# A change to a kernel

A Trainium2 kernel in raw Bass. Each change is traced through the code before it is run; then its result is given, and at the end why.

## The inputs

The reference program's inputs, by name, type and shape:

~~~text
x: float32 [128, 128, 128]
adj: float32 [128, 128, 128]
nodemask: float32 [128, 128]
L0_gnn_W1: float32 [5, 128, 256]
L0_gnn_b1: float32 [5, 256]
L0_gnn_W2: float32 [5, 256, 128]
L0_gnn_b2: float32 [5, 128]
L0_gnn_fusion_w: float32 [5]
L0_ffn_Wg: float32 [8, 128]
L0_ffn_bg: float32 [8]
L0_ffn_W1: float32 [8, 512, 128]
L0_ffn_b1: float32 [8, 512]
L0_ffn_W2: float32 [8, 128, 512]
L0_ffn_b2: float32 [8, 128]
L1_gnn_W: float32 [128, 128]
L1_gnn_b: float32 [128]
L1_ffn_sW1: float32 [128, 128]
L1_ffn_sb1: float32 [128]
L1_ffn_sW2: float32 [128, 128]
L1_ffn_sb2: float32 [128]
L1_ffn_sW3: float32 [128, 128]
L1_ffn_sb3: float32 [128]
L1_ffn_eW1: float32 [4, 128, 128]
L1_ffn_eb1: float32 [4, 128]
L1_ffn_eW2: float32 [4, 128, 64]
L1_ffn_eb2: float32 [4, 64]
L1_ffn_eW3: float32 [4, 64, 128]
L1_ffn_eb3: float32 [4, 128]
L1_ffn_gW: float32 [128, 4]
L1_ffn_gb: float32 [4]
~~~

## The kernel

This version passes the check below. Parts that the changes do not touch are left out, as marked.

~~~python
import numpy as np
import concourse.bass as bass
from concourse import mybir
from contextlib import ExitStack
F32 = mybir.dt.float32
F16 = mybir.dt.float16
F32R = mybir.dt.float32r
I32 = mybir.dt.int32
U16 = mybir.dt.uint16
ALU = mybir.AluOpType
ACT = mybir.ActivationFunctionType
AX = mybir.AxisListType
P = 128
B = 128
N = P
D = P
R = 4
W = R * P
# ... lines 19 to 24 left out
GR = sum(GN)
NG = max(GN)
NGB = sum(GB)
GHID = 256
E0 = 8
H0 = 512
HC = H0 // P
TILE = 512
# ... lines 33 to 41 stand in the diff
E1 = 4
KV = 97
GA = 4
GWID = GHID + 2 * D + 2 + D
BIG = -3.0e38
CODE = 1024
def consts():
    i = np.arange(P)
    ident = np.eye(P, dtype=np.float32)
    sel = np.zeros((2 * GR, 2 * 32), np.float32)
# ... lines 52 to 54 left out
                sel[2 * GOFF[g] + h * GN[g] + n, 32 * h + node] = 1
    before = (i[:, None] < i[None, :]).astype(np.float32)
    b8 = (np.arange(E0)[None, :] < np.arange(E0)[:, None]).astype(np.float32)
    cf = np.concatenate([
        ident,
        np.broadcast_to(np.arange(E0, 0, -1, dtype=np.float32), (P, E0)),
        np.broadcast_to(b8.reshape(1, -1), (P, E0 * E0)),
        np.broadcast_to(np.arange(P, dtype=np.float32), (P, P)),
# ... lines 63 to 68 stand in the diff
        np.broadcast_to(np.arange(P, dtype=np.float32), (P, P)),
        np.broadcast_to(np.arange(NCOL, dtype=np.float32), (P, NCOL)),
    ], axis=1).astype(np.float16)
    selp = np.zeros((2 * R * E1, R, 2, P), np.float32)
    for k in range(R):
        for e in range(E1):
            selp[k * E1 + e::R * E1, k, e // 2, (e % 2) * 64:(e % 2) * 64 + 64] = 1
# ... lines 76 to 88 stand in the diff
    top = ExitStack()
    with top:
        def alloc(ctx, name, shape, dt=F32):
            return ctx.enter_context(nc.sbuf_tensor(name, shape, dt))
        def bank(ctx, name, shape, dt=F32):
            return ctx.enter_context(nc.psum_tensor(name, shape, dt))
        def sem(name):
            return top.enter_context(nc.semaphore(name))
# ... lines 97 to 120 left out
        cf = alloc(top, "cf", [P, CF_W])
        ch = alloc(top, "ch", [P, CH_W], F16)
        mhalf = alloc(top, "mhalf", [P, 2 * R])
        ident = cf[:, CF_ID:CF_ID + P]
        pos_i = alloc(top, "pos_i", [P, 2, B], I32)
        prob = alloc(top, "prob", [P, 2, B])
        dis = alloc(top, "dis", [P, B])
        ids = alloc(top, "ids", [P, NCOL], I32)
# ... lines 129 to 149 left out
        mask = [alloc(lgp, f"mask{k}", [P, B, E0]) for k in range(2)]
        mb = alloc(lgp, "mb", [P, B, E0], F16)
# ... lines 152 to 162 left out
        with ExitStack() as ctx:
            RG = 2 * R
# ... lines 165 to 207 left out
            xl = [alloc(ctx, f"xl{p}", [P, RG, D]) for p in range(2)]
            xt = alloc(ctx, "gxt", [P, 2, W])
            p_y = bank(ctx, "p_y", [P, R, D])
            p_z = bank(ctx, "p_z", [P, R, D])
            p_h = [bank(ctx, f"p_h{c}", [P, W]) for c in range(2)]
# ... lines 213 to 241 left out
            h_done = sem("g_h_done")
# ... lines 243 to 258 left out
            xl_ready = sem("r_xl_ready")
# ... lines 260 to 271 left out
            with nc.Block() as block:
                @block.sync
                def _(sp):
# ... lines 275 to 277 left out
                    def store(j):
                        g, b = order[j]
                        rows = GPT[g] * GN[g]
                        dst = c_d[g][b * R * rows:(b + 1) * R * rows, :].rearrange("(k r) d -> r k d", r=rows)
                        sp.wait_ge(orl_ready, j + 1)
                        sp.dma_start(dst, orl[j % 2][0:rows, :, :]).then_inc(rows_stored[j % 2], 16)
# ... lines 284 to 298 left out
                    def store_normalised(i):
                        sp.wait_ge(xl_ready, 2 * i + 2)
                        sp.dma_start(xln_d.rearrange("(b n) d -> n b d", n=N)[:, RG * i:RG * i + RG, :],
                                     xl[i % 2][:, :, :]).then_inc(xln_stored[i % 2], 16)
                    load(0)
                    sp.dma_start(cf[:, CF_ID:CF_ID + P], cf_d[:, CF_ID:CF_ID + P]).then_inc(id_loaded, 16)
                    sp.dma_start(fw[:, :], fus).then_inc(c_loaded, 16)
                    load(1)
                    sp.dma_start(cf[:, CF_ID + P:CF_W], cf_d[:, CF_ID + P:CF_W]).then_inc(rest_loaded, 16)
                    for t in TURNS:
# ... lines 309 to 331 left out
                        if t == 1:
                            sp.dma_start(ch[:, :], ch_d).then_inc(ch_loaded, 16)
# ... lines 334 to 341 left out
                def _(pool):
# ... lines 343 to 357 left out
                    def roots(b):
                        if b >= 2:
                            pool.wait_ge(xl_ready, 2 * b - 2)
# ... lines 361 to 390 left out
                def _(act):
                    for p in range(2):
                        act.sem_inc(rows_stored[p], 1)
# ... lines 394 to 400 left out
                    for t in TURNS:
# ... lines 402 to 404 left out
                        if third:
                            act.wait_ge(xln_stored[b % 2], 16 * (b // 2) + 1)
                            act.wait_ge(gnb_ready, b + 1)
                            for k in range(RG):
                                ins = nc.scalar.activation(xl[b % 2][:, k, :], xtok[:, RG * b + k, :], ACT.Identity,
                                                           scale=groot[b % 2][:, k:k + 1],
                                                           bias=gnb[b % 2][:, k:k + 1])
                                if k % R == R - 1:
                                    ins.then_inc(xl_ready, 1)
# ... lines 414 to 417 left out
                        if first:
                            act.wait_ge(xsb_ready, t + 1)
                            for k in range(R):
                                last = nc.scalar.activation(xs[p][:, k, :], xg[p][:, k, :], ACT.Identity,
                                                            scale=dsc[p][:, k:k + 1], bias=xsb[p][:, k:k + 1])
# ... lines 423 to 425 left out
                        if middle:
                            for c in range(2):
                                act.wait_ge(h_done, 2 * t + c - 1)
                                nc.scalar.activation(ht[:, c, :], p_h[c][:, :], ACT.Relu,
                                                     bias=wj[1 - p][:, GHID + 2 * D + c:GHID + 2 * D + c + 1])\
# ... lines 431 to 433 left out
                        if back:
                            act.wait_ge(os_ready, t)
                            act.wait_ge(rows_stored[p], 16 * (t // 2) - 15)
                            nc.scalar.activation(orl[p][:, :, :], os_[p][:, :, :], ACT.Relu).then_inc(orl_ready, 1)
                @block.tensor
                def _(pe):
                    def turn_rows(b, h):
                        pe.wait_ge(xl_ready, 2 * b + h + 1)
# ... lines 442 to 448 left out
                    for t in TURNS:
# ... lines 450 to 511 left out
                        if middle:
                            pe.wait_ge(w_got[q], 16 * ((t - 1) // 2) + 16)
                            pe.wait_ge(yt_ready, t)
                            for c in range(2):
                                nc.tensor.matmul(p_h[c][:, :], wj[q][:, c * P:(c + 1) * P], yt[:, :],
                                                 start=True, stop=True).then_inc(h_done, 1)
# ... lines 518 to 520 left out
                def _(dve):
                    nc.vector.memset(ones[:, :], 1.0).then_inc(set_, 1)
                    dve.sem_inc(os_ready, 1)
                    def fusion():
                        dve.wait_ge(c_loaded, 16)
                        nc.vector.reduce_max(fm[:, 0:1], fw[:, :], AX.X).then_inc(fus_s, 1)
                        dve.wait_ge(fus_s, 1)
                        nc.vector.tensor_scalar(fe[:, :], fw[:, :], fm[:, 0:1], None, ALU.subtract).then_inc(fus_s, 1)
                        dve.wait_ge(fus_exp, 1)
                        nc.vector.reduce_sum(fm[:, 1:2], fe[:, :], AX.X).then_inc(fus_s, 1)
# ... lines 531 to 533 left out
                        nc.vector.tensor_scalar(fw[:, :], fe[:, :], fm[:, 2:3], None, ALU.mult).then_inc(fus_s, 1)
# ... lines 535 to 540 left out
                    dve.sem_inc(lg_ready, 1)
# ... lines 542 to 547 left out
                    for t in TURNS:
# ... lines 549 to 557 left out
                        def step(ins):
                            ins.then_inc(tk, 1)
# ... lines 560 to 597 left out
                        if middle:
                            dve.wait_ge(y_done, t)
                            nc.vector.tensor_tensor(ys[:, :, :], p_y[:, :, :],
                                                    dinv[(t - 1) % GA][:, :].unsqueeze(2).to_broadcast([P, R, D]),
                                                    ALU.mult).then_inc(ys_ready, 1)
# ... lines 603 to 618 left out
                        if middle:
# ... lines 620 to 624 left out
                            nc.vector.tensor_scalar(b2w[q][:, :], wj[q][:, GWID - D:GWID], wb[:, jw:jw + 1],
                                                    None, ALU.mult).then_inc(b2_s, 1)
                        if first:
# ... lines 628 to 635 left out
                            nc.vector.scalar_tensor_tensor(xsb[p][:, :], mv[p][:, :, 0], -1.0, dsc[p][:, :],
                                                           ALU.mult, ALU.mult).then_inc(xsb_ready, 1)
                            dve.sem_inc(dinv_s, 1)
                        if back:
                            dve.wait_ge(z_done, t - 1)
                            nc.vector.tensor_tensor(zs[:, :, :], p_z[:, :, :],
                                                    dinv[(t - 2) % GA][:, :].unsqueeze(2).to_broadcast([P, R, D]),
                                                    ALU.mult).then_inc(zs_ready, 1)
# ... lines 644 to 660 left out
                        if search:
# ... lines 662 to 667 left out
                            step(same(wd[:, :, :], lt, tv[1]))
                        if back:
                            dve.wait_ge(o_done, t - 1)
                            dve.wait_ge(b2_s, t - 1)
                            for k in range(R):
                                last = nc.vector.scalar_tensor_tensor(os_[p][:, k, :], p_z[:, k, :],
                                                                      wdi[p][:, k:k + 1], b2w[p][:, :],
                                                                      ALU.mult, ALU.add)
                            last.then_inc(os_ready, 1)
                        if search:
                            after(8)
                            step(nc.vector.tensor_tensor(wd[:, :, :], wd[:, :, :], pri, ALU.mult))
                            nc.vector.tensor_tensor(dif[:, RG * c:RG * c + RG], tv[1][:, :], tv[0][:, :],
                                                    ALU.subtract)
                            after(9)
                            step(largest(tv[2], wd))
                        if logits:
                            dve.wait_ge(lg_done, c + 2)
                            dve.wait_ge(tk, TK * c + 8) if search else None
                            nc.vector.tensor_tensor(lt[:, :, :], p_lg.rearrange("p (b e) -> p b e", e=E0),
                                                    bgs[:, :].unsqueeze(1).to_broadcast([P, RG, E0]), ALU.add)\
                              .then_inc(lg_ready, 1)
                        if search:
                            after(10)
                            step(same(m1, wd, tv[2]))
                        if second:
                            dve.wait_ge(groot_done, b + 1)
                            nc.vector.scalar_tensor_tensor(gnb[u][:, :], gmv[u][:, :, 0], -1.0, groot[u][:, :],
                                                           ALU.mult, ALU.mult).then_inc(gnb_ready, 1)
                        if search:
                            after(11)
                            step(nc.vector.tensor_tensor(mb[:, RG * c:RG * c + RG, :], m0, m1, ALU.add))
        early.close()
        with ExitStack() as ctx:
# ... lines 702 to 757 stand in the diff
            with nc.Block() as block:
                @block.gpsimd
                def _(pool):
# ... lines 761 to 773 stand in the diff
                    sp.dma_start(wall[:, :, :], w_exp).then_inc(w_loaded, 16)
                    for dst, src in ((wgcn[:, :], w_gcn), (bgcn[:, :], b_gcn), (maskt[:, :], mask_t),
                                     (ws[:, :], w_s), (bs[:, :], b_s), (w1[:, :, :], e_w1), (w2[:, :, :], e_w2),
# ... lines 777 to 815 stand in the diff
                    for e in range(E0):
# ... lines 817 to 839 stand in the diff
                def _(dve):
                    count = [0]
                    def step(ins):
# ... lines 843 to 856 stand in the diff
                    step(nc.vector.tensor_single_scalar(cnt_i[:, :], cnt_i[:, :], TILE.bit_length() - 1,
                                                        ALU.logical_shift_right))
                    step(nc.vector.tensor_copy(ntl[:, :], cnt_i[:, :]))
                    step(nc.vector.tensor_tensor(b8[:, :, :], ntl[:, :].unsqueeze(1).to_broadcast([P, E0, E0]),
# ... lines 861 to 906 stand in the diff
                    step(nc.vector.tensor_reduce(tex[:, :], tge[:, :, :], AX.X, ALU.add))
                    step(nc.vector.tensor_scalar(texp[:, :], tex[:, :], float(E0 - 1), None, ALU.min))
                    dve.wait_ge(exp_done, 1)
                    step(nc.vector.tensor_scalar(pm[:, :], dif[:, :], 1.0, None, ALU.add))
                    step(nc.vector.reciprocal(prob[:, 0, :], pm[:, :]))
# ... lines 912 to 923 stand in the diff
            wl = [alloc(ctx, f"wl{p}", [P, WW], F32R) for p in range(2)]
            bc = [alloc(ctx, f"bc{p}", [P, EW - WW]) for p in range(2)]
            xg = [alloc(ctx, f"exg{p}", [P, R, D]) for p in range(2)]
            xh = [alloc(ctx, f"exh{p}", [P, W], F32R) for p in range(2)]
            xl = [alloc(ctx, f"exl{p}", [P, W], F32R) for p in range(2)]
            hr = [alloc(ctx, f"ehr{k}", [P, W]) for k in range(2)]
            hh = alloc(ctx, "ehh", [P, HC, W], F32R)
            hl = alloc(ctx, "ehl", [P, HC, W], F32R)
            yt = [alloc(ctx, f"eyt{p}", [P, W]) for p in range(2)]
            yo = [alloc(ctx, f"eyo{p}", [P, R, D]) for p in range(2)]
            idx = [alloc(ctx, f"eidx{p}", [P, R], I32) for p in range(2)]
            p_x = bank(ctx, "p_ex", [P, R, D])
            p_h = [bank(ctx, f"p_eh{c}", [P, W]) for c in range(HC)]
            p_y = [bank(ctx, f"p_ey{p}", [P, W]) for p in range(2)]
            p_yo = bank(ctx, "p_eyo", [P, R, D])
            cols1 = lambda c: slice(c * P, (c + 1) * P)
            cols2 = lambda c: slice(H0 + c * D, H0 + (c + 1) * D)
# ... lines 941 to 945 left out
            xh_ready = sem("e_xh_ready")
            xl_ready = sem("e_xl_ready")
            h_done = sem("e_h_done")
            hr_ready = sem("e_hr_ready")
            hh_ready = sem("e_hh_ready")
# ... lines 951 to 957 left out
            with nc.Block() as block:
                @block.sync
                def _(sp):
                    dst = y_d.rearrange("(t p) d -> p t d", p=P)
                    for j in range(NTP):
                        p = j % 2
                        sp.wait_ge(yo_ready, j + 1)
                        sp.dma_start(dst[:, j * R:j * R + R, :], yo[p][:, :, :]).then_inc(stored[p], 16)
# ... lines 966 to 968 left out
                def _(pool):
                    def gather(j, p):
                        nc.gpsimd.tensor_copy(idx[p][:, :], ids[:, bass.ds(j * R, R)]).then_inc(idx_ready, 1)
                        pool.wait_ge(idx_ready, j + 1)
                        pool.sem_inc(passed, 1)
                        for k in range(R):
                            pool.indirect_dma_start(
                                out=xg[p][:, k, :], out_offset=None, in_=xln_d,
                                in_offset=bass.IndirectOffsetOnAxis(ap=idx[p][:, k:k + 1], axis=0))\
# ... lines 978 to 984 left out
                def _(act):
                    def evacuate(j, p):
                        act.wait_ge(x_done, j + 1)
                        nc.scalar.activation(xh[p][:, :], p_x[:, :, :].rearrange("p r d -> p (r d)"), ACT.Copy)\
                          .then_inc(xh_ready, 1)
                    def hidden(j, p, c):
                        act.wait_ge(h_done, HC * j + c + 1)
                        act.wait_ge(hl_ready, HC * j + c + 1)
                        nc.scalar.activation(hr[c % 2][:, :], p_h[c][:, :], ACT.Relu, bias=bc[p][:, c:c + 1])\
                          .then_inc(hr_ready, 1)
                        act.wait_ge(hr_ready, HC * j + c + 1)
                        nc.scalar.activation(hh[:, c, :], hr[c % 2][:, :], ACT.Copy).then_inc(hh_ready, 1)
                    def turned(j, i, p):
                        act.wait_ge(yo_done, j + 1)
                        act.wait_ge(stored[p], 8 * i + 1)
                        nc.scalar.activation(yo[p][:, :, :], p_yo[:, :, :], ACT.Copy).then_inc(yo_ready, 1)
# ... lines 1001 to 1012 left out
                        turn(j - j % 2, j % 2, j < NTP - 1, j >= 1)
                    last = NTP - 1
                    turned(last, last - last % 2, last % 2)
                @block.tensor
                def _(pe):
                    def transpose_x(j, p, half):
                        pe.wait_ge(gathered[p], half * 16 * R + 16 * R)
# ... lines 1020 to 1036 stand in the diff
                        pe.wait_ge(yt_ready, j + 1)
                        if not (isinstance(j, int) and j == 0):
                            pe.wait_ge(yo_ready, j)
                        for k in range(R):
                            last = nc.tensor.transpose(p_yo[:, k, :], yt[p][:, k * P:(k + 1) * P], ident)
                        last.then_inc(yo_done, 1)
                    def turn(i, p, after, before):
# ... lines 1044 to 1050 stand in the diff
                        up(j, p, 1)
                        if before:
                            down(j - 1, q, 3)
                        if after:
                            transpose_x(j + 1, q, (j + 1) // 2)
                        up(j, p, 2)
                        pe.wait_ge(w2_ready, j + 1)
                        down(j, p, 0)
# ... lines 1059 to 1070 left out
                def _(dve):
                    dve.sem_inc(stored[0], 1)
                    dve.sem_inc(stored[1], 1)
                    dve.sem_inc(hl_ready, 2)
                    def take(j, p, w, half, ready):
                        cols = slice(half * H0, (half + 1) * H0)
                        nc.vector.tensor_copy(wh[p][:, cols], w[:, cols]).then_inc(wh_ready, 1)
                        dve.wait_ge(wh_ready, 2 * j + half + 1)
                        nc.vector.tensor_tensor(wl[p][:, cols], w[:, cols], wh[p][:, cols].bitcast(F32),
                                                ALU.subtract).then_inc(ready, 1)
                    def of_tile(j):
                        e = dve.value_load(texp[0:1, bass.ds(j, 1)], min_val=0, max_val=E0 - 1)
                        return wall[:, bass.ds(e, 1), :].rearrange("p a w -> p (a w)")
# ... lines 1084 to 1086 left out
                    def x_lo(j, p):
                        dve.wait_ge(xh_ready, j + 1)
                        nc.vector.tensor_tensor(xl[p][:, :], p_x[:, :, :].rearrange("p r d -> p (r d)"),
                                                xh[p][:, :].bitcast(F32), ALU.subtract).then_inc(xl_ready, 1)
                    def h_lo(j, c):
                        dve.wait_ge(hh_ready, HC * j + c + 1)
# ... lines 1093 to 1124 left out
        with ExitStack() as ctx:
# ... lines 1126 to 1160 left out
            p_h = [bank(ctx, f"p_lh{k}", [P, W]) for k in range(2)]
# ... lines 1162 to 1202 left out
            h_done = sem("l_h_done")
# ... lines 1204 to 1209 left out
            with nc.Block() as block:
                @block.sync
                def _(sp):
                    def load(j, p):
                        sp.dma_start(at[p][:, :, :], a_t[:, bass.ds(R * j, R), :]).then_inc(a_loaded[p], 16)
# ... lines 1215 to 1228 left out
                def _(pool):
                    def rows(j, p, c, ks):
                        for k in ks:
                            pool.indirect_dma_start(
                                out=yg[p][:, c, k, :], out_offset=None, in_=y_d,
                                in_offset=bass.IndirectOffsetOnAxis(ap=idx[p][:, c, k:k + 1], axis=0))\
# ... lines 1235 to 1239 left out
                    def body(i, p, complete, norm, aggregate, hidden, finish):
# ... lines 1241 to 1243 left out
                        if more:
# ... lines 1245 to 1247 left out
                            pool.sem_inc(passed, 1)
# ... lines 1249 to 1263 left out
                def _(act):
                    act.sem_inc(stored[0], 1)
                    act.sem_inc(stored[1], 1)
                    act.wait_ge(set_, 2)
                    def relu(c, u, dst, bias):
                        act.wait_ge(h_done, 8 * c + u + 1)
                        nc.scalar.activation(dst, p_h[u % 2][:, :], ACT.Relu, bias=bias).then_inc(h_ready, 1)
                    def normalise(b, k, scale):
                        act.wait_ge(nb_ready[k], b + 1)
                        act.sem_inc(passed, 1)
# ... lines 1274 to 1278 left out
                    def body(i, p, complete, norm, aggregate, hidden, finish):
# ... lines 1280 to 1284 left out
                        if hidden:
                            act.wait_ge(t4_done, j - 2)
                            nc.scalar.activation(x4t[:, :], flat(p_tb), ACT.Copy).then_inc(x4t_ready, 1)
                            act.wait_ge(x4t_ready, j - 2)
                            nc.scalar.activation(x4h[:, :], x4t[:, :], ACT.Copy).then_inc(x4h_ready, 1)
                        if aggregate:
                            act.wait_ge(ag_done, j - 1)
                            nc.scalar.activation(agt[:, :], flat(p_ta), ACT.Copy).then_inc(agt_ready, 1)
# ... lines 1293 to 1295 left out
                        if aggregate:
                            act.wait_ge(hl_done, j - 1)
                            act.sem_inc(passed, 1)
                            for k in range(R):
                                last = nc.scalar.activation(gr[:, k, :], p_tb[:, k, :], ACT.Relu,
                                                            scale=dm[:, bass.ds(R * (j - 2) + k, 1)])
# ... lines 1302 to 1325 left out
                def _(pe):
                    def product(c, u, mms):
# ... lines 1328 to 1330 left out
                        last.then_inc(h_done, 1)
                    def up(c, e):
                        dst = p_h[e % 2][:, :]
# ... lines 1334 to 1338 left out
                        nc.tensor.matmul(dst, w1h[:, e, :], x4l[:, :], start=False, stop=True).then_inc(h_done, 1)
# ... lines 1340 to 1421 left out
                def _(dve):
# ... lines 1423 to 1465 left out
                    def body(i, p, complete, norm, aggregate, hidden, finish):
# ... lines 1467 to 1474 left out
                        def choice(k, r):
                            ins = nc.vector.scalar_tensor_tensor(row(j, r), yg[p][:, k, r, :],
# ... lines 1477 to 1646 left out
def layout(x, adj, nodemask, L0_gnn_W1, L0_gnn_b1, L0_gnn_W2, L0_gnn_b2, L0_gnn_fusion_w, L0_ffn_Wg, L0_ffn_bg,
# ... lines 1648 to 1674 left out
        np.zeros((P, E0, 1), f)], axis=2)
# ... lines 1676 to 1680 left out
    cf, ch, sel, selp = consts()
# ... lines 1682 to 1705 left out
~~~

## The check

Each version is built for the chip and then run in the instruction-level simulator with its race detector on. The run must end, and the outputs must be finite and agree with the reference within bounds. A version can fail by a data race, a semaphore race, a deadlock, NaN or inf, wrong values, a read of memory that it has not written, or a refusal by the build. The simulator fills memory that was never written with NaN and refuses most reads of bytes that still belong to an earlier tile.

## Change 1, to the kernel above

~~~diff
--- before.py
+++ after.py
@@ -33,9 +33,8 @@
 NT = (2 * B * N + E0 * (TILE - 1)) // TILE
 NTP = NT
 TB = 8
-TA = 2
-SC = 16
-MB = (B - SC) // TB
+MB = B // TB
+AHEAD = 5
 NCOL = NTP * R
 WW = HC * P + HC * D
 EW = WW + HC + 2
@@ -63,6 +62,9 @@
         i[:, None].astype(np.float32),
         np.broadcast_to(np.arange(NTP, dtype=np.float32), (P, NTP)),
         (i[:, None] + P * i[None, :] + CODE).astype(np.uint16).view(np.float16).astype(np.float32),
+        TILE * (i[:, None] % E0 == np.arange(E0)[None, :]).astype(np.float32),
+        P * (1.0 - (i[:, None] // E0) % 2).astype(np.float32),
+        -((i[:, None] // E0) % 2).astype(np.float32),
     ], axis=1)
     ch = np.concatenate([
         before, np.ones((P, P), np.float32),
@@ -76,13 +78,13 @@
     return cf, ch, sel, selp
 CF_ID, CF_PRI, CF_B8, CF_T, CF_P, CF_J = 0, P, P + E0, P + E0 + E0 * E0, 2 * P + E0 + E0 * E0, 2 * P + E0 + E0 * E0 + 1
 CF_C = CF_J + NTP
-CF_W = CF_C + B
+CF_Q = CF_C + B
+CF_W = CF_Q + E0 + 2
 CH_U, CH_1, CH_I, CH_H = 0, P, 2 * P, 3 * P
 CH_W = 3 * P + NCOL
 def build(nc, x_tok, x_grp, a_grp, w_grp, fus, wg, bg, w_exp, a_t, w_gcn, b_gcn, mask_t,
           w_s, b_s, e_w1, e_w2, e_w3, b_e, b_out, gw, gb, cf_d, ch_d, sel_d, selp_d, out):
     xln_d = nc.dram_tensor("xln_scratch", (B * N, D), F32, kind="Internal").ap()
-    tab_d = nc.dram_tensor("scattered_ids_scratch", (P * NCOL, 1), I32, kind="Internal").ap()
     y_d = nc.dram_tensor("expert_rows_scratch", (NTP * TILE, D), F32, kind="Internal").ap()
     c_d = [nc.dram_tensor(f"group_rows_scratch{g}", (GB[g] * R * GPT[g] * GN[g], D), F32, kind="Internal").ap()
            for g in range(len(GROUPS))]
@@ -702,56 +704,56 @@
             wide = alloc(ctx, "wide", [P, B, E0])
             dis_g = alloc(ctx, "dis_g", [P, N])
             pm = alloc(ctx, "pm", [P, B])
-            tot = alloc(ctx, "tot", [P, E0], F16)
-            tu = alloc(ctx, "tu", [P, E0, B], F16)
+            tu = alloc(ctx, "tu", [P, B, E0], F16)
             cnt_i = alloc(ctx, "cnt_i", [P, E0], I32)
             ntl = alloc(ctx, "ntl", [P, E0])
             b8 = alloc(ctx, "b8", [P, E0, E0])
             base = alloc(ctx, "base", [P, E0])
+            base4 = alloc(ctx, "base4", [P, E0], F16)
             end = alloc(ctx, "end", [P, E0])
-            base_r = alloc(ctx, "base_r", [P, E0])
-            posf = alloc(ctx, "posf", [P, B, E0])
+            totx = alloc(ctx, "totx", [P, 2, 4 * E0], F16)
+            bsel = alloc(ctx, "bsel", [P, E0])
+            bq = alloc(ctx, "bq", [P, 1])
+            win_i = alloc(ctx, "win_i", [P, MB], I32)
+            neg_win = alloc(ctx, "neg_win", [P, MB])
             pos_f = alloc(ctx, "pos_f", [P, 2, B])
             lo_i = alloc(ctx, "lo_i", [P, 2, B], I32)
-            hi_i = alloc(ctx, "hi_i", [P, 2, B], I32)
+            par_i = alloc(ctx, "par_i", [P, 2, B], I32)
+            lo2 = alloc(ctx, "lo2", [P, 2, B, 2], F16)
+            par = alloc(ctx, "par", [P, 2, B], F16)
+            val = alloc(ctx, "val", [P, 2, B, E0], F16)
+            mt = alloc(ctx, "mt", [P, 2, B // 2, 2, 4 * E0], F16)
+            lc = [alloc(ctx, f"lc{p}", [P, 2, TB, P], F16) for p in range(2)]
+            rows_ = [alloc(ctx, f"window_rows{p}", [P, P], F16) for p in range(2)]
+            gap = [alloc(ctx, f"gap{p}", [P, NCOL], F16) for p in range(2)]
+            oh = alloc(ctx, "oh", [P, MB, NCOL], F16)
+            idh = alloc(ctx, "idh", [P, NCOL], F16)
             tge = alloc(ctx, "tge", [P, NTP, E0])
             tex = alloc(ctx, "tex", [P, NTP])
-            lo_h = alloc(ctx, "lo_h", [P, 2, B], F16)
-            iota_l = alloc(ctx, "iota_l", [P, P, TB], F16)
-            hi_f = alloc(ctx, "hi_f", [P, 2, B])
-            lc = [alloc(ctx, f"lc{p}", [P, 2, P, TB], F16) for p in range(2)]
-            hh = [alloc(ctx, f"hh{p}", [P, TB, 2, NCOL], F16) for p in range(2)]
-            idh = alloc(ctx, "idh", [P, NCOL], F16)
-            gap = [alloc(ctx, f"gap{k}", [P, TA, 2, NCOL], F16) for k in range(2)]
-            neg_hi = alloc(ctx, "neg_hi", [P, 2, B])
-            neg_c = alloc(ctx, "neg_c", [P, B])
-            tab = alloc(ctx, "tab", [P, NCOL], I32)
-            idc = alloc(ctx, "idc", [P, SC], I32)
-            slot_f = alloc(ctx, "slot_f", [P, 2, SC])
-            slot = alloc(ctx, "slot", [P, 2, SC], I32)
-            tab_clear = sem("s_tab_clear")
-            tab_zeroed = sem("s_tab_zeroed")
-            slot_ready = sem("s_slot_ready")
-            scattered = sem("s_scattered")
-            tab_loaded = sem("s_tab_loaded")
-            p_rank = bank(ctx, "p_rank", [P, E0, B])
+            p_rank = [bank(ctx, f"p_rank{h}", [P, B // 2, E0]) for h in range(2)]
             p_tot = bank(ctx, "p_tot", [P, 512])
             p_cnt = bank(ctx, "p_cnt", [P, 512])
+            p_rows = [bank(ctx, f"p_rows{p}", [P, 512]) for p in range(2)]
             p_id = bank(ctx, "p_id", [P, 512])
             p_dis = bank(ctx, "p_dis", [P, 512])
+            p_win = p_dis[:, 2 * P:2 * P + MB]
             s = sem("s_steps")
             exp_done = sem("s_exp_done")
             tot_done = sem("s_tot_done")
             tot_ready = sem("s_tot_ready")
             tu_ready = sem("s_tu_ready")
             cnt_done = sem("s_cnt_done")
+            win_done = sem("s_win_done")
+            base_ready = sem("s_base_ready")
             rank_done = sem("s_rank_done")
+            pad_ready = sem("s_pad_ready")
             hot_ready = sem("s_hot_ready")
-            hot_used = sem("s_hot_used")
-            hi_ready = sem("s_hi_ready")
-            neg_ready = sem("s_neg_ready")
+            rows_done = sem("s_rows_done")
+            rows_ready = sem("s_rows_ready")
+            win_ready = sem("s_win_ready")
             gap_ready = sem("s_gap_ready")
-            act_hot = sem("s_act_hot")
+            gap_used = sem("s_gap_used")
+            id_done = sem("s_id_done")
             dis_turned = sem("s_dis_turned")
             deg_safe = sem("s_deg_safe")
             dis_done = sem("s_dis_done")
@@ -761,13 +763,6 @@
                     pool.wait_ge(deg_safe, 1)
                     nc.gpsimd.tensor_tensor(dis_g[:, :], deg[:, :], mhalf[:, 0:1].to_broadcast([P, N]), ALU.pow)\
                       .then_inc(dis_done, 1)
-                    pool.wait_ge(slot_ready, 1)
-                    pool.wait_ge(tab_zeroed, 16)
-                    for t in range(SC):
-                        for k in range(2):
-                            pool.indirect_dma_start(
-                                out=tab_d, out_offset=bass.IndirectOffsetOnAxis(ap=slot[:, k, t:t + 1], axis=0),
-                                in_=idc[:, t:t + 1], in_offset=None).then_inc(scattered, 16)
                     pool.wait_ge(dis_done, 1)
                 @block.sync
                 def _(sp):
@@ -777,39 +772,40 @@
                                      (w3[:, :, :], e_w3), (be[:, :], b_e), (vraw[:, :, :], b_out),
                                      (gws[:, :], gw), (gbs[:, :], gb), (selraw[:, :, :, :], selp_d)):
                         sp.dma_start(dst, src).then_inc(lc_loaded, 16)
-                    tab_rows = tab_d.rearrange("(l h) o -> l (h o)", h=NCOL)
-                    sp.wait_ge(tab_clear, 1)
-                    sp.dma_start(tab_rows, tab[:, :]).then_inc(tab_zeroed, 16)
-                    sp.wait_ge(scattered, 16 * 2 * SC)
-                    sp.dma_start(tab[:, :], tab_rows).then_inc(tab_loaded, 16)
                     sp.wait_ge(w_loaded, 16)
                     sp.wait_ge(lc_loaded, 16 * NC)
                 @block.scalar
                 def _(act):
                     nc.scalar.activation(dif[:, :], dif[:, :], ACT.Exp).then_inc(exp_done, 1)
-                    nc.scalar.activation(neg_c[:, :], cf[:, CF_C:CF_C + B], ACT.Copy, scale=-1.0)
-                    act.wait_ge(hi_ready, 1)
-                    nc.scalar.activation(neg_hi[:, :, :], hi_f[:, :, :], ACT.Copy, scale=-1.0).then_inc(neg_ready, 1)
-                    act.wait_ge(neg_ready, 1)
+                    zero = ch[:, CH_I:CH_I + 2 * E0].unsqueeze(1).to_broadcast([P, B // 2, 2 * E0])
+                    for k in range(2):
+                        for h in range(2):
+                            last = nc.scalar.activation(mt[:, k, :, h, 2 * E0 * (1 - h):2 * E0 * (1 - h) + 2 * E0],
+                                                        zero, ACT.Copy, scale=0.0)
+                    last.then_inc(pad_ready, 1)
+                    def distance(m):
+                        nc.scalar.activation(gap[m % 2][:, :], ch[:, CH_H:CH_H + NCOL], ACT.Abs,
+                                             bias=neg_win[:, m:m + 1]).then_inc(gap_ready, 1)
+                    def hot(m):
+                        act.wait_ge(gap_ready, m + 1)
+                        last = nc.scalar.activation(oh[:, m, :], gap[m % 2][:, :], ACT.Relu, scale=-1.0, bias=1.0)
+                        if m + 2 < MB:
+                            last.then_inc(gap_used, 1)
+                            act.wait_ge(gap_used, m + 1)
+                            distance(m + 2)
+                    act.wait_ge(win_ready, 1)
+                    for m in range(2):
+                        distance(m)
+                    for m in range(AHEAD):
+                        hot(m)
                     for m in range(MB):
+                        act.wait_ge(rows_done, m + 1)
                         if m >= 2:
-                            act.wait_ge(act_hot, m - 1)
-                        for t in range(TA):
-                            b = TB * m + TB - TA + t
-                            for k in range(2):
-                                last = nc.scalar.activation(gap[m % 2][:, t, k, :], ch[:, CH_H:CH_H + NCOL], ACT.Abs,
-                                                            bias=neg_hi[:, k, b:b + 1])
-                        last.then_inc(gap_ready, 1)
-                        if m >= 2:
-                            act.wait_ge(hot_used, m - 1)
-                        act.wait_ge(gap_ready, m + 1)
-                        for t in range(TA):
-                            b = TB * m + TB - TA + t
-                            for k in range(2):
-                                last = nc.scalar.activation(hh[m % 2][:, TB - TA + t, k, :], gap[m % 2][:, t, k, :],
-                                                            ACT.Relu, scale=neg_c[:, b:b + 1],
-                                                            bias=cf[:, CF_C + b:CF_C + b + 1])
-                        last.then_inc(act_hot, 1)
+                            act.wait_ge(id_done, m - 1)
+                        nc.scalar.activation(rows_[m % 2][:, :], p_rows[m % 2][:, 0:P], ACT.Copy)\
+                          .then_inc(rows_ready, 1)
+                        if m + AHEAD < MB:
+                            hot(m + AHEAD)
                 @block.tensor
                 def _(pe):
                     ones16 = ch[:, CH_1:CH_1 + P]
@@ -817,23 +813,44 @@
                         last = nc.tensor.matmul(p_tot[:, e:e + 1], mb[:, :, e], ones16[:, 0:1], start=True, stop=True)
                     last.then_inc(tot_done, 1)
                     pe.wait_ge(tot_ready, 1)
-                    nc.tensor.matmul(p_cnt[:, 0:E0], ones16, tot[:, :], start=True, stop=True).then_inc(cnt_done, 1)
+                    nc.tensor.matmul(p_cnt[:, 0:E0], ones16, totx[:, 0, 0:E0], start=True, stop=True)\
+                      .then_inc(cnt_done, 1)
+                    earlier = ch[:, CH_U:CH_U + P].rearrange("p (m t) -> p t m", t=TB)
+                    for j in range(4):
+                        for h in range(2):
+                            last = nc.tensor.matmul(p_win[32 * j:32 * j + 32, :], totx[:, h, :], earlier[:, 2 * j + h, :],
+                                                    start=(h == 0), stop=(h == 1))
+                    last.then_inc(win_done, 1)
+                    half = [slice(h * B // 2, (h + 1) * B // 2) for h in range(2)]
+                    for h in range(2):
+                        nc.tensor.matmul(p_rank[h][:, :, :], ch[:, CH_U:CH_U + P], mb[:, half[h], :],
+                                         start=True, stop=False)
                     pe.wait_ge(tu_ready, 1)
                     for h in range(2):
-                        e = slice(h * E0 // 2, (h + 1) * E0 // 2)
-                        nc.tensor.matmul(p_rank[:, e, :], ch[:, CH_U:CH_U + P],
-                                         mb[:, :, e].rearrange("p b e -> p e b"), start=True, stop=False)
-                        nc.tensor.matmul(p_rank[:, e, :], ones16, tu[:, e, :], start=False, stop=True)\
-                          .then_inc(rank_done, 1)
+                        nc.tensor.matmul(p_rank[h][:, :, :], ones16, tu[:, half[h], :], start=False, stop=False)
+                    pe.wait_ge(base_ready, 1)
+                    for h in range(2):
+                        nc.tensor.matmul(p_rank[h][:, :, :], ones16,
+                                         base4[:, :].unsqueeze(1).to_broadcast([P, B // 2, E0]),
+                                         start=False, stop=True).then_inc(rank_done, 1)
+                    def place(m):
+                        pe.wait_ge(rows_ready, m + 1)
+                        nc.tensor.matmul(p_id[:, 0:NCOL], rows_[m % 2][:, :], oh[:, m, :],
+                                         start=(m == 0), stop=(m == MB - 1)).then_inc(id_done, 1)
+                    pe.wait_ge(pad_ready, 1)
                     for m in range(MB):
                         pe.wait_ge(hot_ready, m + 1)
-                        pe.wait_ge(act_hot, m + 1)
-                        for t in range(TB):
-                            for k in range(2):
-                                last = nc.tensor.matmul(p_id[:, 0:NCOL], lc[m % 2][:, k, :, t], hh[m % 2][:, t, k, :],
-                                                        start=(m == 0 and t == 0 and k == 0),
-                                                        stop=(m == MB - 1 and t == TB - 1 and k == 1))
-                        last.then_inc(hot_used, 1)
+                        for j in range(4):
+                            for h in range(2):
+                                for k in range(2):
+                                    last = nc.tensor.matmul(p_rows[m % 2][32 * j:32 * j + 32, 0:P],
+                                                            mt[:, k, m * TB // 2 + j, h, :],
+                                                            lc[m % 2][:, k, 2 * j + h, :],
+                                                            start=(h == 0 and k == 0), stop=(h == 1 and k == 1))
+                        last.then_inc(rows_done, 1)
+                        if m >= 1:
+                            place(m - 1)
+                    place(MB - 1)
                     pe.wait_ge(dis_done, 1)
                     nc.tensor.transpose(p_dis[:, 0:N], dis_g[:, :], ident).then_inc(dis_turned, 1)
                 @block.vector
@@ -843,14 +860,18 @@
                         count[0] += 1
                         ins.then_inc(s, 1)
                         dve.wait_ge(s, count[0])
-                    nc.vector.memset(tab[:, :], 0).then_inc(tab_clear, 1)
+                    nc.vector.memset(totx[:, :, :], 0.0)
                     nc.vector.tensor_scalar(deg[:, :], deg[:, :], 1.0, 1e-8, ALU.add, ALU.add).then_inc(deg_safe, 1)
-                    nc.vector.tensor_copy(iota_l[:, :, :],
-                                               ch[:, CH_I:CH_I + P].unsqueeze(2).to_broadcast([P, P, TB]))
+                    code = cf[:, CF_C:CF_C + B].unsqueeze(2).to_broadcast([P, B, E0])
+                    step(nc.vector.tensor_tensor(val[:, 0, :, :], mask[0][:, :, :], code, ALU.mult))
                     dve.wait_ge(tot_done, 1)
-                    nc.vector.tensor_copy(tot[:, :], p_tot[:, 0:E0]).then_inc(tot_ready, 1)
-                    nc.vector.tensor_tensor(tu[:, :, :], p_tot[:, 0:E0].unsqueeze(2).to_broadcast([P, E0, B]),
-                                            ch[:, CH_U:CH_U + P].unsqueeze(1).to_broadcast([P, E0, B]), ALU.mult)\
+                    for h in range(2):
+                        last = nc.vector.tensor_copy(
+                            totx[:, h, 2 * E0 * h:2 * E0 * h + 2 * E0].rearrange("p (w e) -> p w e", e=E0),
+                            p_tot[:, 0:E0].unsqueeze(1).to_broadcast([P, 2, E0]))
+                    last.then_inc(tot_ready, 1)
+                    nc.vector.tensor_tensor(tu[:, :, :], p_tot[:, 0:E0].unsqueeze(1).to_broadcast([P, B, E0]),
+                                            ch[:, CH_U:CH_U + P].unsqueeze(2).to_broadcast([P, B, E0]), ALU.mult)\
                       .then_inc(tu_ready, 1)
                     dve.wait_ge(cnt_done, 1)
                     step(nc.vector.tensor_scalar(cnt_i[:, :], p_cnt[:, 0:E0], float(TILE - 1), None, ALU.add))
@@ -861,46 +882,64 @@
                                                  cf[:, CF_B8:CF_B8 + E0 * E0].rearrange("p (a b) -> p a b", b=E0),
                                                  ALU.mult))
                     step(nc.vector.tensor_reduce(base[:, :], b8[:, :, :], AX.X, ALU.add))
+                    nc.vector.tensor_scalar(base4[:, :], base[:, :], float(TILE // P), None, ALU.mult)\
+                      .then_inc(base_ready, 1)
+                    step(nc.vector.tensor_tensor(bsel[:, :], base[:, :], cf[:, CF_Q:CF_Q + E0], ALU.mult))
                     nc.vector.tensor_tensor(end[:, :], base[:, :], ntl[:, :], ALU.add)
-                    step(nc.vector.tensor_scalar(base_r[:, :], base[:, :], float(TILE), None, ALU.mult))
-                    for hb in range(2):
-                        dve.wait_ge(rank_done, hb + 1)
-                        e = slice(hb * E0 // 2, (hb + 1) * E0 // 2)
-                        step(nc.vector.tensor_tensor(posf[:, :, e].rearrange("p b e -> p e b"), p_rank[:, e, :],
-                                                     base_r[:, e].unsqueeze(2).to_broadcast([P, E0 // 2, B]), ALU.add))
+                    step(nc.vector.tensor_reduce(bq[:, :], bsel[:, :], AX.X, ALU.add))
+                    dve.wait_ge(win_done, 1)
+                    step(nc.vector.tensor_scalar(win_i[:, :], p_win, bq[:, 0:1], cf[:, CF_Q + E0:CF_Q + E0 + 1],
+                                                 ALU.add, ALU.add))
+                    step(nc.vector.tensor_single_scalar(win_i[:, :], win_i[:, :], P.bit_length(),
+                                                        ALU.logical_shift_right))
+                    nc.vector.tensor_scalar(neg_win[:, :], win_i[:, :], -2.0, cf[:, CF_Q + E0 + 1:CF_Q + E0 + 2],
+                                            ALU.mult, ALU.add).then_inc(win_ready, 1)
+                    nc.vector.tensor_tensor(val[:, 1, :, :], mask[1][:, :, :], code, ALU.mult)
                     for k in range(2):
-                        step(nc.vector.tensor_tensor(wide[:, :, :], mask[k][:, :, :],
-                                                     posf[:, :, :], ALU.mult))
+                        for h in range(2):
+                            b = slice(h * B // 2, (h + 1) * B // 2)
+                            if k == 0:
+                                dve.wait_ge(rank_done, h + 1)
+                            last = nc.vector.tensor_tensor(wide[:, b, :], mask[k][:, b, :], p_rank[h][:, :, :], ALU.mult)
+                        step(last)
                         step(nc.vector.tensor_reduce(pos_f[:, k, :], wide[:, :, :], AX.X, ALU.add))
                     step(nc.vector.tensor_copy(pos_i[:, :, :], pos_f[:, :, :]))
                     nc.vector.tensor_single_scalar(lo_i[:, :, :], pos_i[:, :, :], P - 1, ALU.bitwise_and)
-                    step(nc.vector.tensor_single_scalar(hi_i[:, :, :], pos_i[:, :, :], P.bit_length() - 1,
-                                                        ALU.logical_shift_right))
-                    nc.vector.tensor_copy(lo_h[:, :, :], lo_i[:, :, :])
-                    step(nc.vector.tensor_copy(hi_f[:, :, :], hi_i[:, :, :]))
-                    dve.sem_inc(hi_ready, 1)
-                    iota_c = ch[:, CH_H:CH_H + NCOL]
+                    step(nc.vector.tensor_scalar(par_i[:, :, :], pos_i[:, :, :], P.bit_length() - 1, 1,
+                                                 ALU.logical_shift_right, ALU.bitwise_and))
+                    nc.vector.tensor_copy(lo2[:, :, :, :].rearrange("p k b d -> p (k b) d"),
+                                          lo_i[:, :, :].rearrange("p k b -> p (k b)").unsqueeze(2)
+                                          .to_broadcast([P, 2 * B, 2]))
+                    step(nc.vector.tensor_copy(par[:, :, :], par_i[:, :, :]))
+                    def part(k, c, w):
+                        a = slice(c * B // 4, (c + 1) * B // 4)
+                        return [mt[:, k, a, h, 2 * E0 * h + E0 * w:2 * E0 * h + E0 * w + E0] for h in range(2)]
+                    def half_(x, k, c, h):
+                        return x[:, k, c * B // 2:(c + 1) * B // 2].rearrange("p (i h) -> p h i", h=2)[:, h, :]
+                    iota = ch[:, CH_I:CH_I + P].rearrange("p (a d) -> p a d", d=2)
                     for m in range(MB):
+                        if m % (MB // 2) == 0:
+                            c = m // (MB // 2)
+                            v = val[:, :, c * B // 2:(c + 1) * B // 2, :].rearrange("p k (i h) e -> p k h i e", h=2)
+                            for k in range(2):
+                                for h in range(2):
+                                    last = nc.vector.tensor_tensor(
+                                        part(k, c, 1)[h], v[:, k, h, :, :],
+                                        half_(par, k, c, h).unsqueeze(2).to_broadcast([P, B // 4, E0]), ALU.mult)
+                            step(last)
+                            for k in range(2):
+                                for h in range(2):
+                                    nc.vector.tensor_tensor(part(k, c, 0)[h], v[:, k, h, :, :], part(k, c, 1)[h],
+                                                            ALU.subtract)
                         if m >= 2:
-                            dve.wait_ge(hot_used, m - 1)
+                            dve.wait_ge(rows_done, m - 1)
                         for k in range(2):
-                            nc.vector.tensor_tensor(lc[m % 2][:, k, :, :], iota_l[:, :, :],
-                                                    lo_h[:, k, TB * m:TB * m + TB].unsqueeze(1)
-                                                    .to_broadcast([P, P, TB]), ALU.is_equal)
-                        for t in range(TB - TA):
-                            b = TB * m + t
-                            for k in range(2):
-                                last = nc.vector.tensor_scalar(hh[m % 2][:, t, k, :], iota_c, hi_f[:, k, b:b + 1],
-                                                               cf[:, CF_C + b:CF_C + b + 1], ALU.is_equal, ALU.mult)
+                            last = nc.vector.tensor_tensor(
+                                lc[m % 2][:, k, :, :].rearrange("p t (a d) -> p t a d", d=2),
+                                iota.unsqueeze(1).to_broadcast([P, TB, P // 2, 2]),
+                                lo2[:, k, TB * m:TB * m + TB, :].unsqueeze(2).to_broadcast([P, TB, P // 2, 2]),
+                                ALU.is_equal)
                         last.then_inc(hot_ready, 1)
-                        if m == 0:
-                            nc.vector.tensor_scalar(idc[:, :], cf[:, CF_T + B - SC:CF_T + B], float(P),
-                                                    cf[:, CF_P:CF_P + 1], ALU.mult, ALU.add)
-                            step(nc.vector.tensor_scalar(slot_f[:, :, :], hi_f[:, :, B - SC:B],
-                                                         float(1 - P * NCOL), None, ALU.mult))
-                            step(nc.vector.scalar_tensor_tensor(slot_f[:, :, :], pos_f[:, :, B - SC:B], float(NCOL),
-                                                                slot_f[:, :, :], ALU.mult, ALU.add))
-                            nc.vector.tensor_copy(slot[:, :, :], slot_f[:, :, :]).then_inc(slot_ready, 1)
                     step(nc.vector.tensor_tensor(tge[:, :, :],
                                                  cf[:, CF_J:CF_J + NTP].unsqueeze(2).to_broadcast([P, NTP, E0]),
                                                  end[:, :].unsqueeze(1).to_broadcast([P, NTP, E0]), ALU.is_ge))
@@ -912,12 +951,10 @@
                     step(nc.vector.tensor_tensor(prob[:, 1, :], dif[:, :], prob[:, 0, :], ALU.mult))
                     dve.wait_ge(dis_turned, 1)
                     nc.vector.tensor_copy(dis[:, :], p_dis[:, 0:N])
-                    dve.wait_ge(hot_used, MB)
+                    dve.wait_ge(id_done, MB)
                     step(nc.vector.tensor_copy(idh[:, :], p_id[:, 0:NCOL]))
                     step(nc.vector.tensor_scalar(ids[:, :], idh[:, :].bitcast(U16), float(-CODE), 0.0,
                                                  ALU.add, ALU.max))
-                    dve.wait_ge(tab_loaded, 16)
-                    step(nc.vector.tensor_tensor(ids[:, :], ids[:, :], tab[:, :], ALU.add))
         lgp.close()
         with ExitStack() as ctx:
             wh = [alloc(ctx, f"wh{p}", [P, WW], F32R) for p in range(2)]
@@ -1020,17 +1057,20 @@
                         for k in range(R):
                             last = nc.tensor.transpose(p_x[:, k, :], xg[p][:, k, :], ident)
                         last.then_inc(x_done, 1)
-                    def parts(dst, w_hi, w_lo, a_hi, a_lo, start, stop):
-                        nc.tensor.matmul(dst, w_hi, a_hi, start=start, stop=False)
-                        nc.tensor.matmul(dst, w_hi, a_lo, start=False, stop=False)
-                        return nc.tensor.matmul(dst, w_lo, a_hi, start=False, stop=stop)
                     def up(j, p, c):
-                        parts(p_h[c][:, :], wh[p][:, cols1(c)], wl[p][:, cols1(c)], xh[p][:, :], xl[p][:, :],
-                              True, True).then_inc(h_done, 1)
+                        nc.tensor.matmul(p_h[c][:, :], wh[p][:, cols1(c)], xh[p][:, :], start=True, stop=False)
+                        nc.tensor.matmul(p_h[c][:, :], wl[p][:, cols1(c)], xh[p][:, :], start=False, stop=False)
+                        if c == 0:
+                            pe.wait_ge(xl_ready, j + 1)
+                        nc.tensor.matmul(p_h[c][:, :], wh[p][:, cols1(c)], xl[p][:, :], start=False, stop=True)\
+                          .then_inc(h_done, 1)
                     def down(j, p, c):
+                        pe.wait_ge(hh_ready, HC * j + c + 1)
+                        nc.tensor.matmul(p_y[p][:, :], wh[p][:, cols2(c)], hh[:, c, :], start=c == 0, stop=False)
+                        nc.tensor.matmul(p_y[p][:, :], wl[p][:, cols2(c)], hh[:, c, :], start=False, stop=False)
                         pe.wait_ge(hl_ready, HC * j + c + 3)
-                        last = parts(p_y[p][:, :], wh[p][:, cols2(c)], wl[p][:, cols2(c)], hh[:, c, :], hl[:, c, :],
-                                     c == 0, c == HC - 1)
+                        last = nc.tensor.matmul(p_y[p][:, :], wh[p][:, cols2(c)], hl[:, c, :],
+                                                start=False, stop=c == HC - 1)
                         if c == HC - 1:
                             last.then_inc(y_done, 1)
                     def transpose_y(j, p):
@@ -1044,7 +1084,7 @@
                         j = i + p
                         q = 1 - p
                         pe.wait_ge(w1_ready, j + 1)
-                        pe.wait_ge(xl_ready, j + 1)
+                        pe.wait_ge(xh_ready, j + 1)
                         up(j, p, 0)
                         if before:
                             down(j - 1, q, 2)
~~~

### Trace

1. Diff in order.
 - Constants: `TA`, `SC` go; `MB = B // TB` = 16; `AHEAD = 5`.
 - `consts`: cf gains E0 + 2 = 10 columns at `CF_Q`. `tab_d` is removed.
 - Allocations: `totx`, `base4`, `val`, `mt`, `lo2`, `par`, `oh`, `rows_`, `neg_win` and others replace `hh`, `iota_l`, `posf`, `tab`, slots. PSUM: `p_rank` x2, `p_tot`, `p_cnt`, `p_rows` x2, `p_id`, `p_dis`, with `p_win` inside `p_dis`.
 - Pool and sync: the scatter and table DMAs go, with both sides of their semaphores.
 - ACT: pads of `mt`, `gap`/`oh` one-hots, copies to `rows_`.
 - PE: window counts, rank plus base, a two-stage placement.
 - DVE: windows, parity, `mt`, `lc`.
 - Expert block: `parts` is unrolled, waits move to `xh_ready`, `xl_ready`, `hh_ready`, `hl_ready`.

2. Space. NTP = (32768 + 4088) // 512 = 71 and NCOL = 284. Removed bytes per partition: `hh` 18176, old `gap` 4544, `posf` 4096, `iota_l` 2048, `tab` 1136, `hi_i`, `hi_f`, `neg_hi` 3072, `lo_h` and `neg_c` 1024, small ones about 370: about 34466. Added: `mt` 2*64*2*32*2 = 16384, `oh` 9088, `val` 4096, `par_i` and `lo2` 2048, `par` 512, `rows_` 512, `gap` 1136, small ones about 310: about 34086. `lc` and `tu` keep their size. This block does not grow. PSUM is eight full banks, exactly the eight that exist.

3. cf layout. `CF_C = CF_J + NTP` has B code columns, then `CF_Q` with 8 one-hots times 512, then 128*(1-w), then -w, w = (i // 8) % 2. The concatenate order agrees with `CF_W = CF_Q + E0 + 2`. The host array comes from `consts()`.

4. Totals. `p_tot[b, e]` is the count of column b. The memset of `totx` is followed by `step(...)` on `val`, so the copies come after it. Copy h=0 fills 0..15, h=1 fills 16..31, and `last.then_inc(tot_ready, 1)` covers both. `p_cnt` uses `totx[:, 0, 0:E0]` = the totals. Everything read is written.

5. Window counts. Is it legal to open four groups in one bank? Output `p_win[32 * j:32 * j + 32, :]` has M = 32 at 0/32/64/96, one quadrant each; the Trainium skill's PSUM page says that groups in different quadrants of one bank are independent. Within a quadrant h=0 starts and h=1 adds; the zero halves of `totx` keep rows apart. `earlier[:, 2j+h, :]` has 16 columns with index 8m + 2j + h. Row q = 32j + 16h + 8w + e therefore gets the count of expert e before column 8m + 2j + h.

6. Window arithmetic. `bq` adds 512*base[e]. A column holds at most 128 rows per expert, so its positions touch at most two consecutive windows of 128. Parity 0: (s + 128) >> 8, times 2. For s = 130 (window 1) this is 1, window 2, the even neighbour. Parity 1: 2*(130 >> 8) + 1 = 1. For s = 256: even 2, odd 3. `neg_win` = -2*win - w agrees. `P.bit_length()` is 8, as needed. The two pointer scalars `bq` and cf are both fp32, and one PSUM input is used.

7. Ranks. Each bank gets `before` times mb (start), ones times `tu`, ones times `base4` (stop). 128 * 4 * base = 512*base; base4 is at most 284, exact in fp16. `base4` is written after the step on `base` and released by `base_ready`. DVE reads `p_rank[0]` after `rank_done` 1 while PE may write `p_rank[1]`: another bank. `wide` for k=1 is overwritten only after the stepped reduce. Closed.

8. DVE conversions. `lo_i` has no own step, but the following `step` on `par_i` waits for a later instruction of the FIFO engine. The same holds for `lo2` before `par`. `par_i` is a shift by 7 and then AND 1 on int32, both bit operations; the passing code used integer immediates through `tensor_single_scalar`, and whether the two-op form encodes them alike is builder behaviour, a small residual risk.

9. `mt`. Shape [P, 2, 64, 2, 32]. `part(k, c, w)[h]` writes 8 columns at 16h + 8w over 32 pairs; ACT writes `2 * E0 * (1 - h)` for 16 columns. For h=0: DVE 0..15, ACT 16..31; h=1 the reverse. All 32 columns have a writer and the two engines are disjoint. `pad_ready` and `hot_ready` 1 precede the first matmul. w=1 is val*par, w=0 subtracts it after `step(last)`. At m=8 DVE fills pairs 32..63 while PE reads pairs up to 31 (4*7 + 3). The m=8 matmul waits for `hot_ready` 9, later than those writes.

10. `lc`. Out [P, 8, 64, 2]; iota is broadcast over t, `lo2[:, k, 8m:8m+8, :]` over a. Three free dims per operand fit the three 3-D patterns that the skill's DVE operand page names for tensor_tensor. Both lanes d hold the same lo, so column l compares with lo. `lc[m % 2]` waits `rows_done` >= m-1: at m=2 it needs 1, the matmuls of m=0; at m=15 it needs 14, those of m=13. Sound.

11. First placement. Token t = 2j + h uses `mt[..., 4m + j, h, :]` and `lc[..., 2j + h, :]`. Start is h=0,k=0 per quadrant, four matmuls each. `p_rows[q, l]` gets at most one nonzero code since positions are unique. Codes 1024..17407 as fp16 bits are normal and finite, so products and the F16 copy are exact.

12. Can `p_rows` be overwritten before ACT reads it? At m=2, `place(0)` stood in trip 1 and waited for `rows_ready` 1, the copy out of bank 0. At m=15, `place(13)` waited 14. Reuse is ordered. `rows_[m % 2]` on ACT waits `id_done` >= m-1: at m=2, `place(0)` is done.

13. One-hots on ACT. distance(0), distance(1), then hot(0): waits `gap_ready` 1, writes `oh[0]`, increments `gap_used`, waits 1, distance(2) reuses `gap[0]`. hot(13) issues distance(15); hot(14) and hot(15) issue none. `gap_ready` totals 16. hot(m+5) runs in trip m, so `oh[15]` is written in trip 10, before `rows_ready` 16. Relu(1 - |hi + neg_win|) is 1 only at the window. A window 284 matches no column and has no token. Bias 1.0 as a constant depends on the builder; the passing code shows no float bias other than the default, a second residual risk.

14. Deadlock? PE trip m needs `hot_ready` m+1 and place(m-1) needs `rows_ready` m; ACT trip m-1 needs `rows_done` m and `id_done` m-2, both earlier on PE. DVE needs `rows_done` m-1. No cycle. DVE's final `id_done` 16 equals the 16 place calls. Unfilled slots give 0, then -1024, then max 0.

15. `p_dis` shared. The DVE read of `p_win` precedes `hot_ready` 1; the transpose into `p_dis[:, 0:N]` follows all places on PE. No simultaneous bank access.

16. Expert block. `up` c=0 now issues wh*xh and wl*xh after `xh_ready`, and waits `xl_ready` before xl. `w1_ready` is incremented by the `wl` subtraction, covering both weights. `transpose_x(j + 1)` rewrites `p_x` after up(j, 0) waited for `xl_ready`, so DVE's read of `p_x` is over. `down` waits `hh_ready` HC*j+c+1, the same value as `h_lo`, before hh, and then `hl_ready` HC*j+c+3 with its preset 2. Before up(j, 0) PE has passed down(j-1, 0), so `p_h[0]` was evacuated; up(j, 2) follows down(j-1, 2). Matmul order changes only fp32 summation. PE instructions remain in program order.

17. Weighing. No fault was found. The riskiest new access is `mt`, written by two engines and read while its second half fills; `last.then_inc(pad_ready, 1)`, `hot_ready` and the disjoint column ranges close it. Residual doubt lies in the builder's handling of the 1.0 bias and of the integer pair. The forecast is a pass.

Verdict before the run: it passes the check (chance of passing: 81 in 100).

### Result

The version passed the check.

## Why change 1 passed

A near version failed with a data race:

~~~text
PsumBankConflict: PSUM bank conflict (core 0): DVE READ(p_cnt) and the earlier PE WRITE(p_cnt) both use PSUM bank 3, partitions 0-31, and nothing orders them: the earlier instruction is PE instruction #699 and engine DVE is only synchronized with PE instructions through #697.
Prior Instruction I-3713 :  PE Matmult out=[dt.float32@p_cnt_set+16:[[512, 32], [1, 16]]] in=[dt.float16@ch_set+1:[[668, 128], [8, 16]], dt.float16@totx_set+32:[[64, 128], [1, 32]]] start_tensor_calc=False stop_tensor_calc=True tile_size=(128, 32) tile_position=(0, 0) 
[cut]
~~~

From that version to this one:

~~~diff
--- before.py
+++ after.py
@@ -734,8 +734,8 @@
             p_tot = bank(ctx, "p_tot", [P, 512])
             p_cnt = bank(ctx, "p_cnt", [P, 512])
-            p_win = p_cnt[:, 2 * E0:2 * E0 + MB]
             p_rows = [bank(ctx, f"p_rows{p}", [P, 512]) for p in range(2)]
             p_id = bank(ctx, "p_id", [P, 512])
             p_dis = bank(ctx, "p_dis", [P, 512])
+            p_win = p_dis[:, 2 * P:2 * P + MB]
             s = sem("s_steps")
             exp_done = sem("s_exp_done")
~~~

The easiest place to break is the PSUM bank that holds `p_win`. PE issues the count matmul with `.then_inc(cnt_done, 1)` and then eight window matmuls, of which only the last increments `win_done`. DVE waits `cnt_done` 1 and reads `p_cnt[:, 0:E0]`, possibly while those eight still run.

`p_win = p_dis[:, 2 * P:2 * P + MB]` puts their output in another bank. DVE reads it only after `dve.wait_ge(win_done, 1)`. The other user of `p_dis`, the transpose, is issued after every `place`, behind waits that lead back to DVE's finished window read.

The near version had `p_win = p_cnt[:, 2 * E0:2 * E0 + MB]`. Its message names a PE write at `p_cnt_set+16` that reads `ch_set+1` with step 8 and `totx_set+32`: the window matmul j=0, h=1. It is PE #699, and DVE is synchronized only through #697, likely the count matmul. The DVE read is likely the `cnt_i` tensor_scalar. Their columns are disjoint, which does not help. The message states the rule by bank and partitions, and the Trainium skill's PSUM page agrees: two engines on one bank and quadrant collide even at disjoint columns.

On a chip. No chip run of this version is shown, and a pass in the simulator leaves that open.

The trace in hindsight. The forecast was right. Step 15 came nearest the deciding point: it ordered the `p_win` read against the later transpose in `p_dis`. The trace never set DVE's read after `cnt_done` against the eight window matmuls still running, the overlap that makes a separate bank necessary. Step 7 applied that reasoning to `p_rank` only, and step 17 named `mt` as the main risk. In step 16, "w1_ready is incremented by the wl subtraction" rests on calls to `take` that are left out. The pass settles, for build and simulator, the doubts of steps 8 and 13: the two-op shift and AND on int32, and `bias=1.0`.

To carry over. When matmuls are added after one whose semaphore already releases a reader on another engine, check that their output lies in a different PSUM bank or partition quadrant from the one being read, or that the reader waits for them too, or that PE issues them only behind a wait that leads back to the finished read; disjoint columns are not enough.
